# A change to a kernel

A Trainium2 kernel in Tile for eight cores. Each change is traced through the code before it is run; then its result is given, and at the end why.

## The inputs

From the reference program:

~~~python
kernel_name = 'mk_audio_tower_d1_tok_audfeat512_r4_b992f4'
~~~

The reference program's inputs, by name, type and shape, before any split over the cores:

~~~text
x: bfloat16 [16, 750, 128]
L0_tok_q_w: bfloat16 [128, 128]
L0_tok_q_b: bfloat16 [128]
L0_tok_k_w: bfloat16 [128, 128]
L0_tok_k_b: bfloat16 [128]
L0_tok_v_w: bfloat16 [128, 128]
L0_tok_v_b: bfloat16 [128]
L0_tok_o_w: bfloat16 [128, 128]
L0_tok_o_b: bfloat16 [128]
L0_tok_ln1_g: bfloat16 [128]
L0_tok_ln1_b: bfloat16 [128]
L0_tok_f1_w: bfloat16 [128, 512]
L0_tok_f1_b: bfloat16 [512]
L0_tok_f2_w: bfloat16 [512, 128]
L0_tok_f2_b: bfloat16 [128]
L0_tok_ln2_g: bfloat16 [128]
L0_tok_ln2_b: bfloat16 [128]
L0_tok_conv_w: bfloat16 [128, 128, 3]
L0_tok_conv_b: bfloat16 [128]
L0_attn_attention_weights: bfloat16 [128, 128]
L0_ffn_Wr: bfloat16 [128, 8]
L0_ffn_br: bfloat16 [8]
L0_ffn_W1: bfloat16 [8, 128, 512]
L0_ffn_b1: bfloat16 [8, 512]
L0_ffn_W2: bfloat16 [8, 512, 128]
L0_ffn_b2: bfloat16 [8, 128]
~~~

## The kernel

This version passes the check below.

~~~python
import concourse.tile as tile
import concourse.bass as bass
from concourse import mybir
A = mybir.AluOpType
F = mybir.ActivationFunctionType
X = mybir.AxisListType
f32 = mybir.dt.float32
bf = mybir.dt.bfloat16
f16 = mybir.dt.float16
i32 = mybir.dt.int32
NB, L, D, H, KT = 2, 750, 128, 8, 150
C6, PT = 6, 125
NROW = H * KT
NT, RT = 10, 120
NE, HID = 8, 512
NSTEP, NARY = 6, 17
EPS = 1e-5
def input_shard_spec():
    return {"x": (("core_a", "core_b", "hbm"), None, None)}
def kernel(tc, ins, outs):
    nc = tc.nc
    out = outs[0]
    V, S, G, T = nc.vector, nc.scalar, nc.gpsimd, nc.tensor
    with tc.sbuf_pool(name="sb", bufs=1) as sp, tc.psum_pool(name="ps", bufs=1) as pp:
        def sb(shape, dt, name, tag=None, bufs=1):
            return sp.tile(shape, dt, name=name, tag=tag or name, bufs=bufs)
        turn = [0, 0]
        def big(b, dt=f32, w=None):
            if w is None:
                w = turn[b]
                turn[b] ^= 1
            return pp.tile([128, 1024 if dt != bf else 2048], dt, name=f"p{b}", tag=f"p{b}{w}", bufs=1)
        S.preload_act_table(F.Exp)
        ones = sb([128, 128], bf, "ones"); V.memset(ones[:], 1.0)
        wrm = sb([128, 512], bf, "wrm"); V.memset(wrm[:], 0.0)
        onesf = sb([128, 128], f32, "onesf"); V.memset(onesf[:], 1.0)
        wps = big(0)
        for _ in range(9):
            T.matmul(wps[:, :512], ones[:], wrm[:], start=True, stop=True)
        xt = []
        for b in range(NB):
            xt.append(sb([PT, C6, D], bf, f"xt{b}"))
        cols = sb([128, 12], bf, "cols")
        def col(eng, i, n):
            eng.dma_start(out=cols[:, i:i + 1], in_=ins["L0_tok_" + n].rearrange("(p o) -> p o", o=1))
        wq = sb([D, D], bf, "wq"); wk = sb([D, D], bf, "wk"); wv = sb([D, D], bf, "wv"); wo = sb([D, D], bf, "wo")
        browp = sb([128, 3, D], bf, "browp")
        brp = sb([128, NE], bf, "brp")
        eb1 = sb([128, HID], bf, "eb1")
        eb2 = sb([128, D], bf, "eb2")
        f1w = sb([D, 512], bf, "f1w"); f2w = sb([D, 4, D], bf, "f2w"); cwr = sb([D, D, 3], bf, "cwr")
        wa = sb([D, D], bf, "wa"); wr = sb([D, NE], bf, "wr")
        w1 = sb([D, NE, HID], bf, "w1"); w2 = sb([D, NE, 4, D], bf, "w2")
        sy = nc.sync
        sy.dma_start(out=xt[0][:], in_=ins["x"][0, :, :].rearrange("(p c) d -> p c d", c=C6))
        sy.dma_start(out=wq[:], in_=ins["L0_tok_q_w"][:, :])
        col(sy, 0, "q_b")
        sy.dma_start(out=xt[1][:], in_=ins["x"][1, :, :].rearrange("(p c) d -> p c d", c=C6))
        sy.dma_start(out=wk[:], in_=ins["L0_tok_k_w"][:, :])
        sy.dma_start(out=wv[:], in_=ins["L0_tok_v_w"][:, :])
        col(sy, 1, "k_b")
        col(sy, 2, "v_b")
        ident = sb([128, 128], bf, "ident")
        G.affine_select(out=ident[:], in_=ones[:], pattern=[[-1, 128]], compare_op=A.is_equal, fill=0.0, base=0, channel_multiplier=1)
        BOf = sb([128, 128], f32, "BOf"); BO = sb([128, 128], bf, "BO")
        G.affine_select(out=BOf[:], in_=onesf[:], pattern=[[-16, 8], [0, 16]], compare_op=A.is_ge, fill=0.0, base=0, channel_multiplier=1)
        G.affine_select(out=BOf[:], in_=BOf[:], pattern=[[16, 8], [0, 16]], compare_op=A.is_ge, fill=0.0, base=15, channel_multiplier=-1)
        V.tensor_copy(BO[:], BOf[:])
        gsum = sb([128, 8], f32, "gsum"); jc = sb([128, 2], f32, "jc")
        G.affine_select(out=gsum[:], in_=onesf[:, :8], pattern=[[-16, 8]], compare_op=A.is_ge, fill=0.0, base=0, channel_multiplier=1)
        G.iota(jc[:, 0:1], pattern=[[0, 1]], base=17, channel_multiplier=1, allow_small_or_imprecise_dtypes=True)
        V.reduce_sum(jc[:, 1:2], gsum[:], X.X)
        jcol = sb([128, 1], f32, "jcol")
        V.scalar_tensor_tensor(jcol[:], jc[:, 1:2], -16.0, jc[:, 0:1], A.mult, A.add)
        c0 = 1.00001 / KT
        wk_c = sb([128, NB, NSTEP], f32, "wk_c"); dk_c = sb([128, NB, NSTEP], f32, "dk_c"); t0_c = sb([128, NB], f32, "t0_c")
        for b, sg in ((0, 1.0), (1, -1.0)):
            for s in range(NSTEP):
                V.memset(wk_c[:, b, s:s + 1], sg * c0 * NARY ** -(s + 1))
                dd = (NARY ** -(s + 2) - NARY ** -(s + 1)) if s < NSTEP - 1 else -(NARY ** -(s + 1))
                V.tensor_scalar(dk_c[:, b, s:s + 1], jcol[:], sg * c0 * dd, None, A.mult)
            V.tensor_scalar(t0_c[:, b:b + 1], jcol[:], sg * c0 / NARY, None, A.mult)
        qb, kb, vb, ob, g1, b1, g2, b2 = [cols[:, i:i + 1] for i in range(8)]
        def halves(ps, n=375):
            return ps[:].rearrange("p (a b) -> p a b", b=512)[:, :, :n]
        st = [dict() for _ in range(NB)]
        for b in range(NB):
            d = st[b]
            tp = big(b, bf)
            for c in range(C6):
                T.transpose(tp[:, c * 128:c * 128 + PT], xt[b][:, c, :], ident[:PT, :PT])
            xT = sb([D, C6, PT], bf, f"xT{b}"); xs = sb([D, 1], f32, f"xs{b}")
            S.activation(xT[:], tp[:, :768].rearrange("p (c t) -> p c t", t=128)[:, :, :PT], F.Copy, accum_out=xs[:])
            xTf = xT[:].rearrange("p c t -> p (c t)")
            d.update(xT=xT, xTf=xTf)
            ps = big(b)
            for h in range(2):
                T.matmul(ps[:, h * 512:h * 512 + 375], wq[:], xTf[:, h * 375:(h + 1) * 375], start=True, stop=True)
            q2 = sb([D, L], f32, f"q2{b}", f"sq{b}")
            S.activation(q2[:].rearrange("p (a b) -> p a b", a=2), halves(ps), F.Square, bias=qb)
            rep = big(b)
            for h in range(2):
                T.matmul(rep[:, h * 512:h * 512 + 375], BOf[:], q2[:, h * 375:(h + 1) * 375], start=True, stop=True)
            qr = sb([D, L], f32, f"qr{b}"); qs = sb([D, 1], f32, f"qs{b}")
            S.activation(qr[:].rearrange("p (a b) -> p a b", a=2), halves(rep), F.Copy, accum_out=qs[:])
            wst = sb([128, NSTEP], f32, f"wst{b}"); dst = sb([128, NSTEP], f32, f"dst{b}")
            tt = sb([128, 1], f32, f"tt{b}")
            V.tensor_scalar(tt[:], t0_c[:, b:b + 1], qs[:], None, A.mult)
            V.tensor_scalar(wst[:], wk_c[:, b, :], qs[:], None, A.mult)
            V.tensor_scalar(dst[:], dk_c[:, b, :], qs[:], None, A.mult)
            d.update(qr=qr, wst=wst, dst=dst, tt=tt, xs=xs)
        pSb = [big(b, w=1) for b in range(NB)]
        for s in range(NSTEP):
            for b in range(NB):
                d = st[b]
                cnt = sb([128, 1], f32, f"cnt{b}"); ind = sb([128, 1], bf, f"ind{b}"); tpre = sb([128, 1], f32, f"tpre{b}")
                junk = sb([128, L], bf, f"junk{b}", f"junk{b}")
                if b == 0:
                    V.tensor_scalar(junk[:], d["qr"][:], d["tt"][:], 0.0, A.is_ge, A.add, accum_out=cnt[:])
                    thr = KT - 0.5
                else:
                    S.activation(junk[:], d["qr"][:], F.Sign, bias=d["tt"][:], accum_out=cnt[:])
                    thr = 2 * KT - L - 0.5
                V.tensor_tensor(tpre[:], d["tt"][:], d["dst"][:, s:s + 1], A.add)
                V.tensor_scalar(ind[:], cnt[:], thr, None, A.is_ge)
                pS = pSb[b]
                T.matmul(pS[:, s:s + 1], BO[:], ind[:], start=True, stop=True)
                tn = sb([128, 1], f32, f"tt{b}_{s}")
                V.scalar_tensor_tensor(tn[:], pS[:, s:s + 1], d["wst"][:, s:s + 1], tpre[:], A.mult, A.add)
                d["tt"] = tn
        for t_ in (browp, brp, eb1, eb2):
            G.memset(t_[:], 0.0)
        sy.dma_start(out=wo[:], in_=ins["L0_tok_o_w"][:, :])
        for i, n in enumerate(["o_b", "f2_b", "conv_b"]):
            sy.dma_start(out=browp[0:1, i, :], in_=ins["L0_tok_" + n][None, :])
        for i, n in ((3, "o_b"), (4, "ln1_g"), (5, "ln1_b"), (6, "ln2_g"), (7, "ln2_b")):
            col(sy, i, n)
        sy.dma_start(out=f1w[:], in_=ins["L0_tok_f1_w"][:, :])
        sy.dma_start(out=cols[:, 8:12], in_=ins["L0_tok_f1_b"].rearrange("(k p) -> p k", k=4))
        sy.dma_start(out=f2w[:], in_=ins["L0_tok_f2_w"].rearrange("(k p) d -> p k d", k=4))
        sy.dma_start(out=cwr[:], in_=ins["L0_tok_conv_w"][:, :, :])
        sy.dma_start(out=wa[:], in_=ins["L0_attn_attention_weights"][:, :])
        sy.dma_start(out=wr[:], in_=ins["L0_ffn_Wr"][:, :])
        sy.dma_start(out=brp[0:1, :], in_=ins["L0_ffn_br"][None, :])
        sy.dma_start(out=eb1[0:NE, :], in_=ins["L0_ffn_b1"][:, :])
        sy.dma_start(out=eb2[0:NE, :], in_=ins["L0_ffn_b2"][:, :])
        sy.dma_start(out=w1[:], in_=ins["L0_ffn_W1"].rearrange("e d h -> d e h"))
        sy.dma_start(out=w2[:], in_=ins["L0_ffn_W2"].rearrange("e (k p) o -> p e k o", k=4))
        sel = sb([128, 8], bf, "sel")
        G.affine_select(out=sel[:], in_=ones[:, :8], pattern=[[-16, 8]], compare_op=A.is_equal, fill=0.0, base=0, channel_multiplier=1)
        qmask = sb([128, 8], bf, "qmask"); V.tensor_copy(qmask[:], BOf[:].rearrange("p (g j) -> p g j", j=16)[:, :, 0])
        tri = sb([128, 128], bf, "tri")
        G.affine_select(out=tri[:], in_=ones[:], pattern=[[1, 128]], compare_op=A.is_ge, fill=0.0, base=0, channel_multiplier=-1)
        iotaS = sb([PT, KT, 8], bf, "iotaS")
        G.iota(iotaS[:], pattern=[[1, KT], [0, 8]], base=1, channel_multiplier=0, allow_small_or_imprecise_dtypes=True)
        m8a = sb([RT, 15, 8], f32, "m8a"); m8 = sb([RT, 8], f32, "m8")
        G.affine_select(out=m8a[:], in_=onesf[:RT, :120].rearrange("p (a h) -> p a h", h=8), pattern=[[-8, 15], [-1, 8]], compare_op=A.is_equal, fill=0.0, base=0, channel_multiplier=1)
        V.reduce_sum(m8[:], m8a[:].rearrange("p a h -> p h a"), X.X)
        ra = sb([RT, 15], f32, "ra"); rp = sb([RT, 1], f32, "rp"); rowid = sb([RT, NT], f32, "rowid")
        G.affine_select(out=ra[:], in_=onesf[:RT, :15], pattern=[[-8, 15]], compare_op=A.is_ge, fill=0.0, base=0, channel_multiplier=1)
        V.reduce_sum(rp[:], ra[:], X.X)
        G.iota(rowid[:], pattern=[[15, NT]], base=0, channel_multiplier=0, allow_small_or_imprecise_dtypes=True)
        V.tensor_scalar(rowid[:], rowid[:], rp[:], None, A.add)
        Cm = sb([128, 128], bf, "Cm")
        V.tensor_scalar(Cm[:], ident[:], 1.0 / 128, None, A.subtract)
        mhalf = sb([PT, C6], f32, "mhalf"); V.memset(mhalf[:], -0.5)
        ecode = sb([PT, NE], f32, "ecode")
        G.iota(ecode[:], pattern=[[-1, NE]], base=NE, channel_multiplier=0, allow_small_or_imprecise_dtypes=True)
        iotaD = sb([PT, NE, PT], f16, "iotaD")
        G.iota(iotaD[:], pattern=[[128, NE], [1, PT]], base=0, channel_multiplier=0, allow_small_or_imprecise_dtypes=True)
        iotaN = sb([PT, 128], f16, "iotaN")
        G.iota(iotaN[:], pattern=[[-1, 128]], base=NE, channel_multiplier=0, allow_small_or_imprecise_dtypes=True)
        pcol = sb([PT, 1], f32, "pcol")
        G.iota(pcol[:], pattern=[[0, 1]], base=128 * NE, channel_multiplier=1, allow_small_or_imprecise_dtypes=True)
        for b in range(NB):
            d = st[b]
            xT, xTf = d["xT"], d["xTf"]
            ps = big(b, w=0)
            for h in range(2):
                T.matmul(ps[:, h * 512:h * 512 + 375], wk[:], xTf[:, h * 375:(h + 1) * 375], start=True, stop=True)
            kT = sb([D, L], bf, f"kT{b}")
            S.activation(kT[:].rearrange("p (a b) -> p a b", a=2), halves(ps), F.Identity, bias=kb)
            xm = sb([D, 1], bf, f"xm{b}")
            V.tensor_scalar(xm[:], d["xs"][:], 1.0 / L, None, A.mult)
            ups = big(b, w=0)
            T.matmul(ups[:, 0:1], wv[:], xm[:], start=True, stop=True)
            ucol = sb([D, 1], f32, f"ucol{b}")
            V.tensor_tensor(ucol[:], ups[:, 0:1], vb, A.add)
            nxm = sb([D, 1], bf, f"nxm{b}")
            V.tensor_scalar(nxm[:], d["xs"][:], -1.0 / L, None, A.mult)
            qp = big(b, w=0)
            for c in range(C6):
                T.matmul(qp[:PT, c * 128:(c + 1) * 128], xT[:, c, :], wq[:], start=True, stop=True)
            qt = sb([PT, C6, D], bf, f"qt{b}")
            S.activation(qt[:].rearrange("p c d -> p (c d)"), qp[:PT, :768], F.Copy)
            vp = big(b, w=0)
            for c in range(C6):
                T.matmul(vp[:PT, c * 128:(c + 1) * 128], xT[:, c, :], wv[:], start=True, stop=False)
                T.matmul(vp[:PT, c * 128:(c + 1) * 128], nxm[:, 0:1].to_broadcast([D, PT]), wv[:], start=False, stop=True)
            va = sb([PT, C6, 132], bf, f"va{b}")
            V.memset(va[:, :, 128:129], 1.0)
            S.activation(va[:, :, 0:128], vp[:PT, :768].rearrange("p (c d) -> p c d", d=128), F.Copy)
            d.update(kT=kT, ucol=ucol, qt=qt, va=va)
        colf = sb([128, 12], f32, "colf"); V.tensor_copy(colf[:, 3:], cols[:, 3:])
        g1, g2 = colf[:, 4:5], colf[:, 6:7]
        ob2 = sb([128, 1], f32, "ob2"); V.tensor_tensor(ob2[:], ob, b2, A.add)
        woC = sb([D, D], bf, "woC"); f2C = sb([D, 4, D], bf, "f2C"); mws = sb([D, 5], f32, "mws")
        V.reduce_sum(mws[:, 0:1], wo[:], X.X)
        V.reduce_sum(mws[:, 1:5], f2w[:], X.X)
        V.tensor_scalar(mws[:], mws[:], 1.0 / D, None, A.mult)
        V.tensor_scalar(woC[:], wo[:], mws[:, 0:1], None, A.subtract)
        for k in range(4):
            V.tensor_scalar(f2C[:, k, :], f2w[:, k, :], mws[:, 1 + k:2 + k], None, A.subtract)
        mb = sb([128, 2], f32, "mb")
        V.reduce_sum(mb[:], browp[:, 0:2, :], X.X)
        V.tensor_scalar(mb[:], mb[:], 1.0 / D, None, A.mult)
        for k in range(2):
            V.tensor_scalar(browp[:, k, :], browp[:, k, :], mb[:, k:k + 1], None, A.subtract)
        cw = sb([D, 3, D], bf, "cw")
        cp = big(0, bf)
        for k in range(3):
            T.transpose(cp[:, k * 128:(k + 1) * 128], cwr[:, :, k], ident[:])
        V.tensor_copy(cw[:], cp[:, :384].rearrange("p (k d) -> p k d", k=3))
        def stage_c(b):
            d = st[b]
            mrow = sb([128, L], bf, f"mrow{b}", f"junk{b}")
            if b == 0:
                V.tensor_scalar(mrow[:], d["qr"][:], d["tt"][:], None, A.is_ge)
            else:
                V.tensor_scalar(mrow[:], d["qr"][:], d["tt"][:], 0.0, A.add, A.is_ge)
            mp = big(b)
            for c in range(C6):
                T.matmul(mp[:PT, c * 8:(c + 1) * 8], mrow[:, c * PT:(c + 1) * PT], sel[:], start=True, stop=True)
            mT = sb([PT, C6, 8], bf, f"mT{b}")
            V.tensor_copy(mT[:].rearrange("p c h -> p (c h)"), mp[:PT, :48])
            cum = big(b)
            mTf = mT[:].rearrange("p c h -> p (c h)")
            T.matmul(cum[:PT, 0:48], tri[:PT, :PT], mTf, start=True, stop=False)
            for dl in range(1, C6):
                T.matmul(cum[:PT, dl * 8:48], ones[:PT, :PT], mTf[:, 0:48 - dl * 8], start=False, stop=dl == C6 - 1)
            sv = sb([PT, C6, 8], bf, f"sv{b}")
            V.tensor_tensor(sv[:].rearrange("p c h -> p (c h)"), cum[:PT, 0:48], mTf, A.mult)
            Gm = sb([PT, C6, KT, 8], bf, f"Gm{b}", f"ex{b}")
            for c in range(0, C6, 2):
                V.tensor_tensor(Gm[:, c:c + 2], iotaS[:, None, :, :].to_broadcast([PT, 2, KT, 8]),
                                sv[:, c:c + 2, None, :].to_broadcast([PT, 2, KT, 8]), A.is_equal)
            g0, g1_ = big(b), big(b)
            for c in range(C6):
                for j in range(3):
                    dstp = g0[:, j * 512:j * 512 + 400] if j < 2 else g1_[:, 0:400]
                    T.matmul(dstp, d["qt"][:, c, :], Gm[:, c].rearrange("p s h -> p (s h)")[:, j * 400:(j + 1) * 400],
                             start=c == 0, stop=c == C6 - 1)
            Qb = sb([D, KT, 8], bf, f"Qb{b}")
            for j in range(3):
                srcp = g0[:, j * 512:j * 512 + 400] if j < 2 else g1_[:, 0:400]
                V.scalar_tensor_tensor(Qb[:, j * 50:(j + 1) * 50, :], srcp.rearrange("p (s h) -> p s h", h=8), qb,
                                       qmask[:, None, :].to_broadcast([128, 50, 8]), A.add, A.mult)
            d.update(sv=sv, Qb=Qb[:].rearrange("p s h -> p (s h)"))
            sB = big(b)
            svr = sb([PT, C6, 15, 8], bf, f"svr{b}")
            G.tensor_copy(svr[:], sv[:, :, None, :].to_broadcast([PT, C6, 15, 8]))
            for c in range(C6):
                o = (c // 3) * 512 + (c % 3) * PT
                T.matmul(sB[:RT, o:o + PT], svr[:, c].rearrange("p a h -> p (a h)"), ident[:PT, :PT], start=True, stop=True)
            sBs = sb([RT, L], bf, f"sBs{b}")
            S.activation(sBs[:].rearrange("p (a b) -> p a b", a=2), halves(sB)[:RT], F.Copy)
            d.update(sBs=sBs)
        def stage_d(b):
            d = st[b]
            kT, Qb = d["kT"], d["Qb"]
            nmx = sb([RT, NT], bf, f"nmx{b}")
            for t in range(NT):
                ps = big(b)
                for h in range(2):
                    T.matmul(ps[:RT, h * 512:h * 512 + 375], Qb[:, t * RT:(t + 1) * RT], kT[:, h * 375:(h + 1) * 375], start=True, stop=True)
                V.reduce_max(nmx[:, t:t + 1], halves(ps)[:RT], X.XY, negate=True)
            ex = sb([PT, C6 * NROW], bf, f"ex{b}")
            nblk = C6 * NT
            for g in range(0, nblk, 8):
                ps = big(b)
                nb_ = min(8, nblk - g)
                for bk in range(0, nb_, 4):
                    blks = list(range(g + bk, g + bk + 4))
                    first = True
                    i = 0
                    while i < 4:
                        c, t0 = divmod(blks[i], NT)
                        n = min(4 - i, NT - t0)
                        T.matmul(ps[:PT, bk * 128 + i * RT:bk * 128 + (i + n) * RT], kT[:, c * PT:(c + 1) * PT],
                                 Qb[:, t0 * RT:(t0 + n) * RT], start=first, stop=False)
                        first = False
                        i += n
                    for i, blk in enumerate(blks):
                        t = blk % NT
                        T.matmul(ps[:PT, bk * 128 + i * RT:bk * 128 + (i + 1) * RT], nmx[:, t:t + 1].to_broadcast([RT, PT]),
                                 ident[:RT, :RT], start=False, stop=i == 3)
                S.activation(ex[:, g * RT:(g + nb_) * RT].rearrange("p (a b) -> p a b", b=480),
                             halves(ps, 480)[:PT, :nb_ // 4], F.Exp, scale=0.25)
            d.update(ex=ex)
            Sm = sb([RT, NT, L], bf, f"Sm{b}", f"Sm{b}")
            for t in range(NT):
                V.tensor_scalar(Sm[:, t, :], d["sBs"][:], rowid[:, t:t + 1], None, A.is_equal)
            asel = sb([RT, NT, D], bf, f"asel{b}")
            for t0 in range(0, NT, 5):
                ps = big(b)
                off = [(i // 3) * 512 + (i % 3) * 130 for i in range(5)]
                for i in range(5):
                    t = t0 + i
                    for c in range(C6):
                        T.matmul(ps[:RT, off[i]:off[i] + 129], ex[:, c * NROW + t * RT:c * NROW + (t + 1) * RT],
                                 d["va"][:, c, 0:129], start=c == 0, stop=c == C6 - 1)
                for i0, n in ((0, 3), (3, 2)):
                    vw = ps[:RT, off[i0]:off[i0] + 130 * n].rearrange("p (t k) -> p t k", k=130)
                    ri = sb([RT, 3], f32, f"ri{b}"); rm = sb([RT, 3, 8], f32, f"rm{b}")
                    V.reciprocal(ri[:, :n], vw[:, :, 128])
                    V.tensor_tensor(rm[:, :n, :], ri[:, :n, None].to_broadcast([RT, n, 8]), m8[:, None, :].to_broadcast([RT, n, 8]), A.mult)
                    V.tensor_tensor(asel[:, t0 + i0:t0 + i0 + n, :].rearrange("p t (h e) -> p t h e", e=16),
                                    vw[:, :, 0:128].rearrange("p t (h e) -> p t h e", e=16),
                                    rm[:, :n, :, None].to_broadcast([RT, n, 8, 16]), A.mult)
            ps = big(b)
            for h in range(2):
                for t in range(NT):
                    T.matmul(ps[:, h * 512:h * 512 + 375], asel[:, t, :], Sm[:, t, h * 375:(h + 1) * 375], start=t == 0, stop=t == NT - 1)
            aT = sb([D, L], bf, f"aT{b}")
            S.activation(aT[:].rearrange("p (a b) -> p a b", a=2), halves(ps), F.Identity, bias=d["ucol"][:])
            d.update(aT=aT)
        def rstd_of(ps, b, nm):
            sq = sb([PT, C6, D], f32, f"sq{b}", f"sq{b}"); ss = sb([PT, C6], f32, f"ss{b}"); rs = sb([PT, C6], f32, f"rs{nm}{b}")
            S.activation(sq[:].rearrange("p c d -> p (c d)"), ps[:PT, :768], F.Square)
            V.reduce_sum(ss[:], sq[:], X.X)
            V.tensor_scalar(ss[:], ss[:], 1.0 / D, EPS, A.mult, A.add)
            G.tensor_tensor(rs[:], ss[:], mhalf[:], A.pow)
            return rs
        def v6(ps):
            return ps[:PT, :768].rearrange("p (c d) -> p c d", d=D)
        def stage_f(b):
            d = st[b]
            aT, xT = d["aT"], d["xT"]
            ps = big(b)
            for c in range(C6):
                o = ps[:PT, c * 128:(c + 1) * 128]
                T.matmul(o, aT[:, c * PT:(c + 1) * PT], woC[:], start=True, stop=False)
                T.matmul(o, xT[:, c, :], Cm[:], start=False, stop=False)
                T.matmul(o, ones[:, :PT], browp[:, 0, :], start=False, stop=True)
            rs = rstd_of(ps, b, "a")
            hn = sb([PT, C6, D], bf, f"hn{b}", f"h2{b}")
            V.tensor_tensor(hn[:], v6(ps), rs[:, :, None].to_broadcast([PT, C6, D]), A.mult)
            tp = big(b, bf)
            for c in range(C6):
                T.transpose(tp[:, c * 128:c * 128 + PT], hn[:, c, :], ident[:PT, :PT])
            h1T = sb([D, C6, PT], bf, f"h1T{b}")
            S.activation(h1T[:], tp[:, :768].rearrange("p (c t) -> p c t", t=128)[:, :, :PT], F.Identity, bias=b1, scale=g1)
            h1f = h1T[:].rearrange("p c t -> p (c t)")
            ao = big(b)
            for h in range(2):
                T.matmul(ao[:, h * 512:h * 512 + 375], wo[:], aT[:, h * 375:(h + 1) * 375], start=True, stop=True)
            aoT = sb([D, L], f32, f"aoT{b}", f"qr{b}")
            S.activation(aoT[:].rearrange("p (a b) -> p a b", a=2), halves(ao), F.Identity, bias=ob2[:])
            ff = sb([D, 4, L], bf, f"ff{b}", f"Sm{b}")
            for k in range(4):
                fp = big(b)
                for h in range(2):
                    T.matmul(fp[:, h * 512:h * 512 + 375], f1w[:, k * 128:(k + 1) * 128], h1f[:, h * 375:(h + 1) * 375], start=True, stop=True)
                o = ff[:, k, :].rearrange("p (a b) -> p a b", a=2)
                if k != 1:
                    S.activation(o, halves(fp), F.Relu, bias=colf[:, 8 + k:9 + k])
                else:
                    V.tensor_scalar(o, halves(fp), colf[:, 8 + k:9 + k], 0.0, A.add, A.max)
            ps = big(b)
            for c in range(C6):
                o = ps[:PT, c * 128:(c + 1) * 128]
                T.matmul(o, h1T[:, c, :], Cm[:], start=True, stop=False)
                for k in range(4):
                    T.matmul(o, ff[:, k, c * PT:(c + 1) * PT], f2C[:, k, :], start=False, stop=False)
                T.matmul(o, ones[:, :PT], browp[:, 1, :], start=False, stop=True)
            rs = rstd_of(ps, b, "b")
            h2 = sb([PT, C6, D], bf, f"h2{b}")
            V.tensor_tensor(h2[:], v6(ps), rs[:, :, None].to_broadcast([PT, C6, D]), A.mult)
            tp = big(b, bf)
            for c in range(C6):
                T.transpose(tp[:, c * 128:c * 128 + PT], h2[:, c, :], ident[:PT, :PT])
            fT = sb([D, 8, PT], bf, f"fT{b}")
            V.scalar_tensor_tensor(fT[:, 1:7, :], tp[:, :768].rearrange("p (c t) -> p c t", t=128)[:, :, :PT], g2,
                                   aoT[:].rearrange("p (c t) -> p c t", t=PT), A.mult, A.add)
            V.memset(fT[:, 0, 0:1], 0.0)
            V.memset(fT[:, 7, PT - 1:PT], 0.0)
            V.tensor_copy(fT[:, 0, 1:PT], fT[:, 6, 0:PT - 1])
            V.tensor_copy(fT[:, 7, 0:PT - 1], fT[:, 1, 1:PT])
            ps = big(b)
            for c in range(C6):
                o = ps[:PT, c * 128:(c + 1) * 128]
                for k in range(3):
                    T.matmul(o, fT[:, c + k, :], cw[:, k, :], start=k == 0, stop=False)
                T.matmul(o, ones[:, :PT], browp[:, 2, :], start=False, stop=True)
            r0 = sb([PT, 3, D], f32, f"r0{b}", f"sq{b}"); h = sb([PT, 3, D], f32, f"h{b}")
            pv = v6(ps).rearrange("p (j e) d -> p j e d", e=2)
            S.activation(r0[:], pv[:, :, 0, :], F.Relu)
            V.tensor_tensor(h[:], pv[:, :, 1, :], r0[:], A.max)
            d.update(h=h)
        def plain_ln(h, b, nm, dst_):
            stt = sb([PT, 3, 6], f32, f"bst{b}"); mv = sb([PT, 3, 2], f32, f"mv{b}"); rs = sb([PT, 3], f32, f"lrs{nm}{b}")
            for c in range(3):
                V.bn_stats(stt[:, c, :], h[:, c, :])
            for c in range(3):
                V.bn_aggr(mv[:, c, :], stt[:, c, :])
            V.tensor_scalar(rs[:], mv[:, :, 1], EPS, None, A.add)
            G.tensor_tensor(rs[:], rs[:], mhalf[:, :3], A.pow)
            for c in range(3):
                V.tensor_scalar(dst_[:, c, :], h[:, c, :], mv[:, c, 0:1], rs[:, c:c + 1], A.subtract, A.mult)
        def stage_g(b):
            d = st[b]
            h = d["h"]
            n = sb([PT, 3, D], bf, f"n{b}")
            plain_ln(h, b, "a", n)
            tp = big(b, bf)
            for c in range(3):
                T.transpose(tp[:, c * 128:c * 128 + PT], n[:, c, :], ident[:PT, :PT])
            nT = sb([D, 3, PT], bf, f"nT{b}")
            V.tensor_copy(nT[:], tp[:, :384].rearrange("p (c t) -> p c t", t=128)[:, :, :PT])
            nTf = nT[:].rearrange("p c t -> p (c t)")
            pj = big(b)
            T.matmul(pj[:, :375], wa[:], nTf, start=True, stop=True)
            pjT = sb([D, 375], bf, f"pjT{b}")
            V.tensor_copy(pjT[:], pj[:, :375])
            th = sb([PT, 3, 375], f32, f"th{b}", f"ex{b}")
            s0, s1 = big(b), big(b)
            for c in range(3):
                o = s0[:PT, c * 512:c * 512 + 375] if c < 2 else s1[:PT, :375]
                T.matmul(o, pjT[:, c * PT:(c + 1) * PT], nTf, start=True, stop=True)
            S.activation(th[:, 0:2, :], halves(s0)[:PT], F.Tanh)
            S.activation(th[:, 2, :], s1[:PT, :375], F.Tanh)
            nm = sb([PT, 3], f32, f"nm{b}"); rsum = sb([PT, 3], f32, f"rsum{b}")
            V.reduce_max(nm[:], th[:], X.X, negate=True)
            P = sb([PT, 3, 375], bf, f"P{b}", f"h1T{b}")
            for c in range(3):
                S.activation(P[:, c, :], th[:, c, :], F.Exp, bias=nm[:, c:c + 1], accum_out=rsum[:, c:c + 1])
            V.reciprocal(rsum[:], rsum[:])
            pt = big(b, bf)
            for tcn in range(3):
                for sc in range(3):
                    T.transpose(pt[:PT, tcn * 512 + sc * 128:tcn * 512 + sc * 128 + PT], P[:, sc, tcn * PT:(tcn + 1) * PT], ident[:PT, :PT])
            PTt = sb([PT, 3, 3, PT], bf, f"PTt{b}", f"asel{b}")
            for tcn in range(3):
                V.tensor_copy(PTt[:, tcn], pt[:PT, tcn * 512:tcn * 512 + 384].rearrange("p (s t) -> p s t", t=128)[:, :, :PT])
            av = big(b)
            for sc in range(3):
                for tcn in range(3):
                    T.matmul(av[:PT, sc * 128:(sc + 1) * 128], PTt[:, tcn, sc, :], n[:, tcn, :], start=tcn == 0, stop=tcn == 2)
            hh = sb([PT, 3, D], f32, f"hh{b}")
            for sc in range(3):
                V.scalar_tensor_tensor(hh[:, sc, :], av[:PT, sc * 128:(sc + 1) * 128], rsum[:, sc:sc + 1], h[:, sc, :], A.mult, A.add)
            n2 = sb([PT, 3, D], bf, f"n2{b}")
            plain_ln(hh, b, "b", n2)
            d.update(hh=hh, n2=n2)
        def stage_m(b):
            d = st[b]
            n2 = d["n2"]
            tp = big(b, bf)
            for c in range(3):
                T.transpose(tp[:, c * 128:c * 128 + PT], n2[:, c, :], ident[:PT, :PT])
            n2T = sb([D, 3, PT], bf, f"n2T{b}")
            S.activation(n2T[:], tp[:, :384].rearrange("p (c t) -> p c t", t=128)[:, :, :PT], F.Copy)
            lgp = big(b)
            for c in range(3):
                T.matmul(lgp[:PT, c * 8:(c + 1) * 8], n2T[:, c, :], wr[:], start=True, stop=False)
                T.matmul(lgp[:PT, c * 8:(c + 1) * 8], ones[:, :PT], brp[:], start=False, stop=True)
            lv = lgp[:PT, :24].rearrange("p (c e) -> p c e", e=NE)
            lg = sb([PT, 3, NE], f32, f"lg{b}"); mx = sb([PT, 3], f32, f"mx{b}"); mx2 = sb([PT, 3], f32, f"mx2{b}")
            V.reduce_max(mx[:], lv, X.X)
            V.tensor_tensor(lg[:], lv, mx[:, :, None].to_broadcast([PT, 3, NE]), A.is_equal)
            V.tensor_tensor(lg[:], lg[:], ecode[:, None, :].to_broadcast([PT, 3, NE]), A.mult)
            V.reduce_max(mx2[:], lg[:], X.X)
            cd = sb([PT, 3], f32, f"cd{b}")
            V.tensor_scalar(cd[:], mx2[:], -128.0, pcol[:, 0:1], A.mult, A.add)
            Dg = sb([PT, 3, NE * PT], bf, f"Dg{b}", f"Sm{b}")
            ohp = sb([PT, 3, 128], bf, f"ohp{b}")
            for c in range(3):
                V.tensor_scalar(Dg[:, c, :], iotaD[:].rearrange("p e t -> p (e t)"), cd[:, c:c + 1], None, A.is_equal)
            for c in range(3):
                V.tensor_scalar(ohp[:, c, :], iotaN[:], mx2[:, c:c + 1], None, A.is_equal)
            xm = sb([D, NE, 3, PT], bf, f"xm{b}", f"ex{b}")
            for c in range(3):
                ps = big(b)
                for j in range(2):
                    T.matmul(ps[:, j * 512:j * 512 + 500], n2[:, c, :], Dg[:, c, j * 500:(j + 1) * 500], start=True, stop=True)
                for j in range(2):
                    o = xm[:, 4 * j:4 * j + 4, c, :]
                    i_ = ps[:, j * 512:j * 512 + 500].rearrange("p (e t) -> p e t", t=PT)
                    if j == 0:
                        S.activation(o, i_, F.Copy)
                    else:
                        V.tensor_copy(o, i_)
            op = big(b, bf)
            for c in range(3):
                T.transpose(op[:, c * 128:c * 128 + PT], ohp[:, c, :], ident[:PT, :PT])
            ohT = sb([128, 3, PT], bf, f"ohT{b}")
            S.activation(ohT[:], op[:, :384].rearrange("p (c t) -> p c t", t=128)[:, :, :PT], F.Copy)
            ohf = ohT[:].rearrange("p c t -> p (c t)")
            hT = sb([D, 4, 375], bf, f"hT{b}", f"fT{b}")
            for k0 in (0, 2):
                ps = big(b)
                for k in (k0, k0 + 1):
                    o = ps[:, (k % 2) * 512:(k % 2) * 512 + 375]
                    for e in range(NE):
                        T.matmul(o, w1[:, e, k * 128:(k + 1) * 128], xm[:, e].rearrange("p c t -> p (c t)"), start=e == 0, stop=False)
                    T.matmul(o, eb1[:, k * 128:(k + 1) * 128], ohf, start=False, stop=True)
                    if k % 2 == 0:
                        S.activation(hT[:, k, :], o, F.Relu)
                    else:
                        V.tensor_scalar(hT[:, k, :], o, 0.0, None, A.max)
            Y = sb([PT, 3, NE, D], bf, f"Y{b}", f"ex{b}")
            for c in range(3):
                ps = big(b)
                for j in range(2):
                    for k in range(4):
                        T.matmul(ps[:PT, j * 512:(j + 1) * 512], hT[:, k, c * PT:(c + 1) * PT], w2[:, 4 * j:4 * j + 4, k, :], start=k == 0, stop=k == 3)
                    o = Y[:, c, 4 * j:4 * j + 4, :].rearrange("p e o -> p (e o)")
                    if j == 0:
                        S.activation(o, ps[:PT, 0:512], F.Copy)
                    else:
                        V.tensor_copy(o, ps[:PT, 512:1024])
            ps = big(b)
            for c in range(3):
                o = ps[:PT, c * 128:(c + 1) * 128]
                for e in range(NE):
                    T.matmul(o, Dg[:, c, e * PT:(e + 1) * PT], Y[:, c, e, :], start=e == 0, stop=False)
                T.matmul(o, ohT[:, c, :], eb2[:], start=False, stop=True)
            ot = sb([PT, 3, D], bf, f"ot{b}")
            V.tensor_tensor(ot[:], ps[:PT, :384].rearrange("p (c d) -> p c d", d=D), d["hh"][:], A.add)
            d.update(ot=ot)
        for b in range(NB):
            stage_c(b)
        ov = out.rearrange("(r b) (p c) d -> b p r (c d)", b=NB, c=3)
        every = [sb([PT, 8, 3 * D], bf, f"every{b}") for b in range(NB)]
        with tc.collective(replica_groups=[list(range(8))], shared_outs=[e[:] for e in every], sems=2) as cc:
            for b in range(NB):
                stage_d(b)
                stage_f(b)
                stage_g(b)
                stage_m(b)
                cc.remote_dma_broadcast_einops(every[b][:], st[b]["ot"][:].rearrange("p c d -> p (c d)"), remote_sem=cc.sems[b], repeat="R p f -> S p R f")
            for b in range(NB):
                cc.wait_inc(cc.sems[b], 16, acquire=[every[b][:]])
                nc.sync.dma_start(out=ov[b], in_=every[b][:])
~~~

## The check

Each version is built for the chip and then run in the instruction-level simulator with its race detector on. The run must end, and the outputs must be finite and agree with the reference within bounds. A version can fail by a data race, a semaphore race, a deadlock, NaN or inf, wrong values, a read of memory that it has not written, or a refusal by the build. The simulator fills memory that was never written with NaN and refuses most reads of bytes that still belong to an earlier tile. Tile gives a tile its slot at its first write; tiles of one tag take their slots in the order in which the code first writes them, while other ready work may be reordered; a deadlock over slots is found when the kernel is built.

## Change 1, to the kernel above

~~~diff
--- before.py
+++ after.py
@@ -15,6 +15,8 @@
 NE, HID = 8, 512
 NSTEP, NARY = 6, 17
 EPS = 1e-5
+RLO, RHI = 1e-30, 1e30
+EG = mybir.EngineType
 def input_shard_spec():
     return {"x": (("core_a", "core_b", "hbm"), None, None)}
 def kernel(tc, ins, outs):
@@ -265,15 +267,16 @@
             sBs = sb([RT, L], bf, f"sBs{b}")
             S.activation(sBs[:].rearrange("p (a b) -> p a b", a=2), halves(sB)[:RT], F.Copy)
             d.update(sBs=sBs)
-        def stage_d(b):
+        def stage_d(b, exact):
             d = st[b]
             kT, Qb = d["kT"], d["Qb"]
-            nmx = sb([RT, NT], bf, f"nmx{b}")
-            for t in range(NT):
-                ps = big(b)
-                for h in range(2):
-                    T.matmul(ps[:RT, h * 512:h * 512 + 375], Qb[:, t * RT:(t + 1) * RT], kT[:, h * 375:(h + 1) * 375], start=True, stop=True)
-                V.reduce_max(nmx[:, t:t + 1], halves(ps)[:RT], X.XY, negate=True)
+            if exact:
+                nmx = sb([RT, NT], bf, f"nmx{b}")
+                for t in range(NT):
+                    ps = big(b)
+                    for h in range(2):
+                        T.matmul(ps[:RT, h * 512:h * 512 + 375], Qb[:, t * RT:(t + 1) * RT], kT[:, h * 375:(h + 1) * 375], start=True, stop=True)
+                    V.reduce_max(nmx[:, t:t + 1], halves(ps)[:RT], X.XY, negate=True)
             ex = sb([PT, C6 * NROW], bf, f"ex{b}")
             nblk = C6 * NT
             for g in range(0, nblk, 8):
@@ -287,10 +290,10 @@
                         c, t0 = divmod(blks[i], NT)
                         n = min(4 - i, NT - t0)
                         T.matmul(ps[:PT, bk * 128 + i * RT:bk * 128 + (i + n) * RT], kT[:, c * PT:(c + 1) * PT],
-                                 Qb[:, t0 * RT:(t0 + n) * RT], start=first, stop=False)
+                                 Qb[:, t0 * RT:(t0 + n) * RT], start=first, stop=not exact and i + n == 4)
                         first = False
                         i += n
-                    for i, blk in enumerate(blks):
+                    for i, blk in enumerate(blks if exact else ()):
                         t = blk % NT
                         T.matmul(ps[:PT, bk * 128 + i * RT:bk * 128 + (i + 1) * RT], nmx[:, t:t + 1].to_broadcast([RT, PT]),
                                  ident[:RT, :RT], start=False, stop=i == 3)
@@ -299,8 +302,9 @@
             d.update(ex=ex)
             Sm = sb([RT, NT, L], bf, f"Sm{b}", f"Sm{b}")
             for t in range(NT):
-                V.tensor_scalar(Sm[:, t, :], d["sBs"][:], rowid[:, t:t + 1], None, A.is_equal)
+                (G if t in (2, 5, 8) and not exact else V).tensor_scalar(Sm[:, t, :], d["sBs"][:], rowid[:, t:t + 1], None, A.is_equal)
             asel = sb([RT, NT, D], bf, f"asel{b}")
+            ri = sb([RT, NT], f32, f"ri{b}")
             for t0 in range(0, NT, 5):
                 ps = big(b)
                 off = [(i // 3) * 512 + (i % 3) * 130 for i in range(5)]
@@ -311,9 +315,10 @@
                                  d["va"][:, c, 0:129], start=c == 0, stop=c == C6 - 1)
                 for i0, n in ((0, 3), (3, 2)):
                     vw = ps[:RT, off[i0]:off[i0] + 130 * n].rearrange("p (t k) -> p t k", k=130)
-                    ri = sb([RT, 3], f32, f"ri{b}"); rm = sb([RT, 3, 8], f32, f"rm{b}")
-                    V.reciprocal(ri[:, :n], vw[:, :, 128])
-                    V.tensor_tensor(rm[:, :n, :], ri[:, :n, None].to_broadcast([RT, n, 8]), m8[:, None, :].to_broadcast([RT, n, 8]), A.mult)
+                    tt0 = t0 + i0
+                    rm = sb([RT, 3, 8], f32, f"rm{b}")
+                    V.reciprocal(ri[:, tt0:tt0 + n], vw[:, :, 128])
+                    V.tensor_tensor(rm[:, :n, :], ri[:, tt0:tt0 + n, None].to_broadcast([RT, n, 8]), m8[:, None, :].to_broadcast([RT, n, 8]), A.mult)
                     V.tensor_tensor(asel[:, t0 + i0:t0 + i0 + n, :].rearrange("p t (h e) -> p t h e", e=16),
                                     vw[:, :, 0:128].rearrange("p t (h e) -> p t h e", e=16),
                                     rm[:, :n, :, None].to_broadcast([RT, n, 8, 16]), A.mult)
@@ -323,7 +328,7 @@
                     T.matmul(ps[:, h * 512:h * 512 + 375], asel[:, t, :], Sm[:, t, h * 375:(h + 1) * 375], start=t == 0, stop=t == NT - 1)
             aT = sb([D, L], bf, f"aT{b}")
             S.activation(aT[:].rearrange("p (a b) -> p a b", a=2), halves(ps), F.Identity, bias=d["ucol"][:])
-            d.update(aT=aT)
+            d.update(aT=aT, ri=ri)
         def rstd_of(ps, b, nm):
             sq = sb([PT, C6, D], f32, f"sq{b}", f"sq{b}"); ss = sb([PT, C6], f32, f"ss{b}"); rs = sb([PT, C6], f32, f"rs{nm}{b}")
             S.activation(sq[:].rearrange("p c d -> p (c d)"), ps[:PT, :768], F.Square)
@@ -533,11 +538,32 @@
         ov = out.rearrange("(r b) (p c) d -> b p r (c d)", b=NB, c=3)
         every = [sb([PT, 8, 3 * D], bf, f"every{b}") for b in range(NB)]
         with tc.collective(replica_groups=[list(range(8))], shared_outs=[e[:] for e in every], sems=2) as cc:
+            stage_d(0, False)
+            stage_f(0)
+            stage_d(1, False)
+            okc = sb([RT, 2, NT], f32, "okc"); okn = sb([128, 1], bf, "okn"); okf = sb([1, 1], i32, "okf")
+            V.memset(okn[:], 0.0)
             for b in range(NB):
-                stage_d(b)
-                stage_f(b)
-                stage_g(b)
-                stage_m(b)
+                V.tensor_scalar(okc[:, b, :], st[b]["ri"][:], RLO, None, A.is_ge)
+                V.scalar_tensor_tensor(okc[:, b, :], st[b]["ri"][:], RHI, okc[:, b, :], A.is_le, A.mult)
+            okr = sb([RT, 1], f32, "okr")
+            V.reduce_sum(okr[:], okc[:], X.XY)
+            V.tensor_copy(okn[:RT, :], okr[:])
+            okp = big(0)
+            T.matmul(okp[:, 0:1], ones[:], okn[:], start=True, stop=True)
+            V.tensor_scalar(okf[:], okp[0:1, 0:1], float(2 * NROW), None, A.is_lt)
+            bad = nc.values_load(okf[0:1, 0:1], engines=[EG.PE, EG.Activation, EG.DVE, EG.Pool], min_val=0, max_val=1,
+                                 skip_runtime_bounds_check_because="a comparison gives 0 or 1")
+            with tc.If(bad > 0):
+                stage_d(0, True)
+                stage_f(0)
+                stage_d(1, True)
+            stage_g(0)
+            stage_f(1)
+            stage_m(0)
+            stage_g(1)
+            stage_m(1)
+            for b in range(NB):
                 cc.remote_dma_broadcast_einops(every[b][:], st[b]["ot"][:].rearrange("p c d -> p (c d)"), remote_sem=cc.sems[b], repeat="R p f -> S p R f")
             for b in range(NB):
                 cc.wait_inc(cc.sems[b], 16, acquire=[every[b][:]])
~~~

### Trace

1. Hunks in order.
   - Constants `RLO, RHI` and `EG` are added.
   - `stage_d(b, exact)` puts `nmx` and its ten score passes under `if exact`. The exp scores get `stop=not exact and i + n == 4`, and the loop subtracting the maximum is empty when not exact.
   - Three of the ten `Sm` compares go to `G` when not exact.
   - `ri` becomes `[RT, NT]`, one tile per call, exported with `aT`.
   - The main body runs `stage_d(0, False)`, `stage_f(0)`, `stage_d(1, False)`. It builds a flag (`okc`, `okr`, `okn`, `okp`, `okf`), loads it into registers, and repeats those three calls with `exact=True` under `tc.If(bad > 0)`.
   - `stage_g(0)`, `stage_f(1)`, `stage_m(0)`, `stage_g(1)`, `stage_m(1)` follow, then both broadcasts.

2. Score groups without the maximum. For g=0, bk=0: blocks 0..3, `divmod(0, 10)` = (0, 0), n=4, one matmul of 480 columns with start and stop both true. For g=8, bk=0: blocks 8..11. The first piece has t0=8, n=2, start true, stop false; the second has c=1, t0=0, n=2, i+n=4, start false, stop true. The second piece's columns are 240..479, disjoint from 0..239. The first matmul's start cleared the bits over the bank, so the second overwrites, as the Trainium skill's PSUM page states. For the last group, g=56: nb_=4, only bk=0, blocks 56..59, t0=6, n=4. Every column the exp reads is written. Closed.

3. Is `ri` complete before `okc` reads it? With t0=0: tt0=0, n=3 writes columns 0..2, and tt0=3, n=2 writes 3..4. With t0=5: columns 5..7 and 8..9. All ten are written on 120 partitions for each b. `st[b]["ri"]` is read at trace time before the guarded calls replace it, so it names the unguarded tiles. Closed.

4. Flag arithmetic. `okc[:, b, :]` is written by `is_ge`, then multiplied in place by `is_le`, so both b are filled. `okr` is at most 20 per partition, exact in bf16. `okn` is zeroed on 128 partitions and then written on 120. The matmul contracts 128 rows with ones and gives 120·20 = 2400 in `okp[0, 0]`. `2 * NROW` = 2·1200 = 2400, so `is_lt` gives 0 when every reciprocal lies in range and `bad` is 0. VectorE reads PSUM and writes int32 to SBUF, which is legal. Ordinary inputs give finite exponential sums well inside 1e30, so the expected run does not take the branch.

5. Operands on GpSimd. The moved compares read `sBs` and `rowid` in SBUF and write `Sm` in SBUF; none touches PSUM. `Sm[:, 2]`, `[:, 5]`, `[:, 8]` are disjoint columns of a tile whose accesses Tile orders. Nothing wrong here.

6. PSUM slots. Tags are p00, p01, p10, p11, each 4 KiB, two banks, eight in all. `okp = big(0)` flips the parity for b=0. Does any stage hold one tile across two later `big(b)` calls? `stage_f` holds `ps` until `hn` is made and then takes `tp`; `stage_g` holds `s0, s1` and takes the next after both tanh reads. Alternation does not depend on parity, so no slot cycle appears. SBUF growth is a few hundred bytes.

7. Does the guarded block find its inputs alive? It reads `kT`, `Qb`, `sBs`, `va`, `ucol` and `xT`, each in its own tag and not reused before. `aoT` takes `qr0` in the unguarded `stage_f(0)`, but only `stage_c` reads `qr`, and that has finished. The inputs are there.

8. Which tiles cross out of the guarded block? `stage_d` ends with `d.update(aT=aT, ri=ri)` and `stage_f` with `d.update(h=h)`. Python executes the body of `with tc.If` once while tracing, whatever the runtime flag is. The guarded calls therefore run `aT = sb([D, L], bf, f"aT{b}")` and `h = sb([PT, 3, D], f32, f"h{b}")` again and replace the dictionary entries. After the block, `st[0]["h"]` is the guarded `h0` and `st[1]["aT"]` is the guarded `aT1`; the unguarded ones are no longer named.

9. Who writes those bytes under that name? The guarded `h0` is written only by `V.tensor_tensor(h[:], pv[:, :, 1, :], r0[:], A.max)` inside the block; the guarded `aT1` only by `S.activation(aT[:]..., F.Identity, bias=d["ucol"][:])` inside the block. By step 4 `bad` is 0, and neither instruction executes.

10. Does the shared slot close this? Both `h0` tiles have tag `h0` with bufs=1, so they share an address, and the numbers there are the unguarded pass's results. The intent seems to be that a skipped block leaves those values in place. The bytes would be numerically right. The simulator, however, refuses most reads of bytes that still belong to an earlier tile, and the bytes of `h0` were last written as the unguarded tile. The guarded tile's first write, which would take the slot over, sits inside the skipped block.

11. First reader after the block: `stage_g(0)` takes `h = d["h"]`, and `plain_ln` issues `V.bn_stats(stt[:, c, :], h[:, c, :])` for c=0. That reads bytes owned by the earlier `h0`. `stage_f(1)` repeats the pattern with `aT1` as the matmul's stationary operand at c=0. Neither read has any write under its own name on the taken path. This does not depend on the schedule.

12. Remaining places. `engines=[PE, Activation, DVE, Pool]` covers every engine the guarded calls use, since no `nc.sync` line occurs inside. The broadcasts moved behind both `stage_m` calls; `ot0` and `ot1` have separate tags, and each waits on its own `cc.sems[b]` for 16. The printed lines do not show whether a collective context accepts an `If`; the Trainium skill does not say.

13. Weighing. The arithmetic, PSUM groups, slots and flag hold. The certain point is the read after the skipped block of tiles first written inside it: `h0` in `bn_stats`, then `aT1`. The forecast is a refused read of an earlier tile's bytes. What remains for a pass is that the same-slot leftover is accepted; a build objection to the conditional is a smaller possibility.

Verdict before the run: it reads memory that it has not written, or goes out of bounds (chance of passing: 27 in 100).

### Result

The version read memory that it had not written, or went out of bounds.

~~~text
concourse.bass_interp.WorkerFailure: Worker process crashed during simulation: 1 (exit code 1), 2 (exit code 1), 3 (exit code 1), 4 (exit code 1), 5 (exit code 1), 6 (exit code 1), 7 (exit code 1), 8 (exit code 1)
Worker 1 raised RuntimeError: Attempt to read data for sbuf tensor h0_1502 (id: 221) accessed memory that's potentially conflicting with
- h0_935 (line 28, id: 184)
(The other workers' errors are in this exception's `raised`, and on stderr.)
~~~

## Trying a fix

Steps 8 to 11 found this fault: `h0_1502` is the guarded `h`, first written inside the skipped block, and `h0_935` the unguarded one still owning the bytes. `aT1` repeats the slip in `stage_f(1)`. The guarded pass must write into the tiles that already exist.

~~~diff
--- before.py
+++ after.py
@@ -327,5 +327,5 @@
                 for t in range(NT):
                     T.matmul(ps[:, h * 512:h * 512 + 375], asel[:, t, :], Sm[:, t, h * 375:(h + 1) * 375], start=t == 0, stop=t == NT - 1)
-            aT = sb([D, L], bf, f"aT{b}")
+            aT = d["aT"] if exact else sb([D, L], bf, f"aT{b}")
             S.activation(aT[:].rearrange("p (a b) -> p a b", a=2), halves(ps), F.Identity, bias=d["ucol"][:])
             d.update(aT=aT, ri=ri)
@@ -398,5 +398,6 @@
                     T.matmul(o, fT[:, c + k, :], cw[:, k, :], start=k == 0, stop=False)
                 T.matmul(o, ones[:, :PT], browp[:, 2, :], start=False, stop=True)
-            r0 = sb([PT, 3, D], f32, f"r0{b}", f"sq{b}"); h = sb([PT, 3, D], f32, f"h{b}")
+            r0 = sb([PT, 3, D], f32, f"r0{b}", f"sq{b}")
+            h = d["h"] if "h" in d else sb([PT, 3, D], f32, f"h{b}")
             pv = v6(ps).rearrange("p (j e) d -> p j e d", e=2)
             S.activation(r0[:], pv[:, :, 0, :], F.Relu)
~~~

After the block, `stage_g(0)` reads the one `h0` and `stage_f(1)` the one `aT1`, both written whole before the block; a taken block overwrites them. The other guarded tiles are read only within the guarded calls. No tile or byte is added. The risk is longer lives for `aT0`, `aT1` and `h0`, each alone under its tag, and a later fault around the conditional that the first read hid. A pass is likely. Chance of passing: 83 in 100.

The patched version passed the check.

The run confirms that the two shared tiles let the skipped path through the simulator; the patched version was not run on a chip. It keeps the whole change. On the skipped path it gives the two results one tile name instead of two. The addresses and the values there are the same as before, so by the code the patch answers the checker's refusal and does not change what the skipped path computes. The first run's message shows a skipped block, and the flag is computed as before, so the exact pass under `tc.If` likely stays unexercised. The two lines were not tested apart. No other tile made inside the block is read after it.

## Why change 1 failed

The rule that decides the case is the check's own: the simulator refuses most reads of bytes that still belong to an earlier tile, even where the slot and the numbers would be right. Before the change each stage ran once per `b`, so `d.update(h=h)` and `d.update(aT=aT)` always named the tile that had just been written.

By the code, a chip would find the unguarded values at the same address, so only the checker objects on this path; a chip was not run.

The trace in hindsight. The forecast was right, and steps 8 to 11 decided it.

Step 7 is false in one place: "only `stage_c` reads `qr`". The threshold loop also reads `d["qr"][:]`, in `V.tensor_scalar(junk[:], ...)` and `S.activation(junk[:], ...)`; both precede `stage_c`, so its conclusion stands. Step 12 is wrong that `ot0` and `ot1` each wait on `cc.sems[b]`: `cc.wait_inc` only announces the count, and it is the store's read of `every[b]`, named in `acquire=`, that waits for 16; nothing in the forecast turned on this.

Recounted: 120·20 = 2400 = 2·1200, and the 480-column groups, hold.

The result settles step 13's doubt: the same-slot leftover is refused here. Step 12's doubt, whether a collective context accepts an `If`, is settled for the build by the first run, which reached simulation, and for the simulated path by the patched version, which passed.

To carry over. When a conditional block repeats calls that create tiles and store them for later stages, check that every tile read after the block was written under that name on the path that skips it, even where the slot is the same.
